# A change to a kernel

A Trainium2 kernel in Tile. Each change is traced through the code before it is run; then its result is given, and at the end why.

## The inputs

From the reference program:

~~~python
kernel_name = 'mk_conv_attn_hybrid_d2_conv_nhwc384_2615e8'
~~~

The reference program's inputs, by name, type and shape:

~~~text
x: float32 [4, 32, 32, 384]
L0_conv_w_q: float32 [384, 384]
L0_conv_b_q: float32 [384]
L0_conv_w_off0: float32 [3, 3, 64, 384]
L0_conv_b_off0: float32 [384]
L0_conv_ln_g: float32 [384]
L0_conv_ln_b: float32 [384]
L0_conv_w_offp: float32 [64, 2]
L0_conv_w_k: float32 [384, 384]
L0_conv_b_k: float32 [384]
L0_conv_w_v: float32 [384, 384]
L0_conv_b_v: float32 [384]
L0_conv_w_out: float32 [384, 384]
L0_conv_b_out: float32 [384]
L0_conv_rpe: float32 [63, 63, 6]
L1_attn_qkv_w: float32 [384, 1152]
L1_attn_qkv_b: float32 [1152]
L1_attn_proj_w: float32 [384, 384]
L1_attn_proj_b: float32 [384]
L1_attn_lambda_k1: float32 [12, 32]
L1_attn_lambda_v1: float32 [12, 32]
L1_attn_lambda_k2: float32 [12, 32]
L1_attn_lambda_v2: float32 [12, 32]
L1_ffn_gate_w: float32 [384, 4]
L1_ffn_gate_b: float32 [4]
L1_ffn_w1: float32 [4, 384, 1536]
L1_ffn_b1: float32 [4, 1536]
L1_ffn_w2: float32 [4, 1536, 384]
L1_ffn_b2: float32 [4, 384]
~~~

## The kernel

This version passes the check below. Parts that the changes do not touch are left out, as marked.

~~~python
import math
from contextlib import ExitStack
import numpy as np
import concourse.bass as bass
import concourse.tile as tile
from concourse import mybir
from concourse.masks import make_identity
from concourse._compat import with_exitstack
F32 = mybir.dt.float32
I32 = mybir.dt.int32
AF = mybir.ActivationFunctionType
ALU = mybir.AluOpType
AX = mybir.AxisListType
PSUM = bass.MemoryType.PSUM
DRAM = bass.MemoryType.DRAM
P = 128
B, HI, WI, NC = 4, 32, 32, 384
N = HI * WI
NB = N // P
CK = NC // P
G, GC = 6, 64
# ... lines 22 to 27 left out
WIN = 33
WROWS = 33
H1, D1 = 12, 32
E_N, HID = 4, 1536
# ... lines 32 to 35 left out
N_BLK = sum(p[2] for p in PHASES)
def bc(ap, axis, n):
    dims = [list(d) for d in ap.ap]
    dims.insert(axis, [0, n])
    return bass.AP(ap.tensor, ap.offset, dims)
# ... lines 41 to 49 left out
):
    nc = tc.nc
    ctx.enter_context(nc.allow_non_contiguous_dma(reason="images and small vectors"))
    dram = ctx.enter_context(tc.tile_pool(name="dram", bufs=1, space=DRAM))
    const = ctx.enter_context(tc.tile_pool(name="const", bufs=1))
    out_t = out.rearrange("b h w c -> b (h w) c")
    out_r = out.rearrange("b h w c -> (b h w) c")
    xs_in = x.rearrange("b h w c -> b (h w) c")
    ident = const.tile([P, P], F32, tag="ident", name="ident")
# ... lines 59 to 61 left out
    BK, BV, BQ, BO = CK, 2 * CK, 3 * CK, 4 * CK
    B1 = BO + G
    NROW = B1 + E_N * HC
    cols = const.tile([P, NROW], F32, tag="cols", name="cols")
    ab_ctx = ExitStack()
    ab = ab_ctx.enter_context(tc.tile_pool(name="ab", bufs=1, side="right"))
    bw = [ab.tile([P, NB, G, 4], F32, tag=f"bw{b}", name=f"bw{b}") for b in range(B)]
    widx = [ab.tile([P, NB, G], I32, tag=f"widx{b}", name=f"widx{b}") for b in range(B)]
    q_d = [dram.tile([CK, P, N], F32, tag=f"q_d{b}", name=f"q_d{b}") for b in range(B)]
    k_d = [dram.tile([CK, P, N], F32, tag=f"k_d{b}", name=f"k_d{b}") for b in range(B)]
    v_d = [dram.tile([N, NC], F32, tag=f"v_d{b}", name=f"v_d{b}") for b in range(B)]
    img = [dram.tile([G * NPIX, 2 * GC], F32, tag=f"img{b}", name=f"img{b}") for b in range(B)]
    x1_d = [dram.tile([N, NC], F32, tag=f"x1_d{b}", name=f"x1_d{b}") for b in range(B)]
# ... lines 75 to 92 left out
    with tc.tile_pool(name="a_w", bufs=1) as aw, tc.tile_pool(name="a_1", bufs=1) as a1, tc.tile_pool(
        name="a_2", bufs=2
    ) as a2, tc.tile_pool(name="a_s", bufs=2) as asm, tc.tile_pool(
        name="a_mm", bufs=4, space=PSUM
    ) as pmm, tc.tile_pool(name="a_tr", bufs=2, space=PSUM) as ptr, tc.tile_pool(
        name="a_st", bufs=2, space=PSUM
    ) as pst:
# ... lines 100 to 105 left out
        for at, src, n in (
            (0, b_q, CK),
            (BK, b_k, CK),
            (BV, b_v, CK),
            (BQ, qkv_b[0:NC], CK),
        ):
# ... lines 112 to 128 left out
        for g in range(G):
            r0 = (g % 2) * GC
# ... lines 131 to 215 left out
        def front(b):
            xt = xin[b]
            inv = 1.0 / (N * (NC // 32))
            def group_mean(src, name):
                ps = pst.tile([P, 512], F32, tag="st", name=f"ps_{name}")
                for k in range(NB):
                    r0 = 32 * (k % 4)
# ... lines 223 to 229 left out
                ps = pst.tile([P, 512], F32, tag="st", name=f"ps2_{name}")
# ... lines 231 to 243 left out
                t = a2.tile([P, NB // 2, NC], F32, tag="half", bufs=1, name=f"sq{b}_{f}")
# ... lines 245 to 247 left out
            va = group_mean(lambda k: sq[k // 4][:, k % 4, :], f"gvar{b}")
            r = rstd_of(asm, va, 1e-5, [P, 32], f"grstd{b}")
            nc.vector.tensor_tensor(by_group(xn), by_group(xn), of_group(r), ALU.mult)
            yield
            xnT = a1.tile([P, CK, N], F32, tag="T", name=f"xnT{b}")
            for k0 in range(0, NB, 4):
                transposed(xnT[:, :, k0 * P : (k0 + 4) * P], xn[:, k0 : k0 + 4, :], f"xn{b}_{k0}")
            yield
            qpad = a1.tile([P, CK, WP, WP], F32, tag="qpad", name=f"qpad{b}")
            nc.gpsimd.memset(qpad, 0.0)
            for c in range(CK):
                for f in range(2):
                    ps = pmm.tile([P, 512], F32, tag="mm", name=f"psq{b}_{c}_{f}")
                    for cc in range(CK):
                        nc.tensor.matmul(
                            ps,
# ... lines 264 to 268 left out
                    nc.scalar.activation(
                        qpad[:, c, 1 + 16 * f : 17 + 16 * f, 1 : WP - 1],
                        ps.rearrange("p (y x) -> p y x", x=WI),
                        AF.Identity,
                        bias=cols[:, c : c + 1],
                    )
                    qt = a2.tile([P, 512], F32, tag="kt", name=f"qt{b}_{c}_{f}")
                    nc.scalar.activation(qt, ps, AF.Identity, bias=cols[:, c : c + 1])
                    nc.sync.dma_start(q_d[b][c][:, f * 512 : (f + 1) * 512], qt)
                yield
            iv = image(b).rearrange("g y x e c -> y x e g c")
            for k in range(NB):
                for r4 in range(4):
                    for e in range(2):
                        nc.sync.dma_start(
                            iv[1 + 4 * k + r4 - e, 1 : WP - 1, e, :, :],
                            xn[32 * r4 : 32 * r4 + 32, k, :].rearrange("p (g c) -> p g c", c=GC),
                        )
            yield
            o = a1.tile([P, NB, NC], F32, tag="o", name=f"o{b}")
            oh = o.rearrange("p (f j) c -> p j f c", f=2)
            for c in range(CK):
                ps = [pmm.tile([P, 512], F32, tag="mm", name=f"pso{b}_{c}_{s}") for s in range(2)]
                for t in range(9):
                    dy, dx = divmod(t, 3)
                    for s in range(2):
                        half = slice(s * GC, (s + 1) * GC)
                        for f in range(2):
                            nc.tensor.matmul(
                                ps[s][f * GC : (f + 1) * GC, :],
                                wc[half, t, c, :],
                                qpad[half, c, 16 * f + dy : 16 * f + dy + 16, dx : dx + WI],
# ... lines 301 to 303 left out
                yield
                for s in range(2):
                    at = BO + 2 * c + s
                    oT = a2.tile([P, 512], F32, tag="oT", name=f"oT{b}_{c}_{s}")
                    nc.scalar.activation(oT, ps[s], AF.Identity, bias=cols[:, at : at + 1])
                    pt = ptr.tile([P, 512], F32, tag="tr", name=f"pt_o{b}_{c}_{s}")
                    for j in range(4):
                        nc.tensor.transpose(
                            pt[:, j * P : (j + 1) * P], oT[:, j * P : (j + 1) * P], ident
                        )
                    c0 = c * P + s * GC
                    nc.scalar.copy(
                        oh[:, :, :, c0 : c0 + GC], pt.rearrange("p (j f c) -> p j f c", j=4, f=2)
                    )
                yield
            mv = asm.tile([P, NB, 2], F32, tag="mv", name=f"omv{b}")
            for k in range(NB):
                st = asm.tile([P, 6], F32, tag="bn", name=f"obn{b}_{k}")
                nc.vector.bn_stats(st, o[:, k, :])
                nc.vector.bn_aggr(mv[:, k, :], st)
            normed[b] = o, mv
        def tail(b):
# ... lines 326 to 329 left out
            for k in range(NB):
                nc.scalar.activation(
                    o[:, k, :], o[:, k, :], AF.Identity, scale=r[:, k : k + 1], bias=mr[:, k : k + 1]
                )
            nc.vector.tensor_tensor(o, o, bc(lng[:, :], 1, NB), ALU.mult)
            nc.vector.tensor_tensor(o, o, bc(lnb[:, :], 1, NB), ALU.add)
            nc.scalar.activation(o, o, AF.Gelu)
            yield
            off = asm.tile([P, NB, G, 2], F32, tag="off", name=f"off{b}")
            for t in range(2):
                for f in range(2):
                    blocks = slice(4 * f, 4 * f + 4)
                    pr = a2.tile([P, NB // 2, NC], F32, tag="half", bufs=1, name=f"pr{b}_{t}_{f}")
                    nc.vector.tensor_tensor(
                        pr.rearrange("p k (g c) -> p (k g) c", c=GC),
                        o[:, blocks, :].rearrange("p k (g c) -> p (k g) c", c=GC),
                        bc(wp[:, :, t], 1, NB // 2 * G),
                        ALU.mult,
                    )
                    nc.vector.tensor_reduce(
                        off[:, blocks, :, t], pr.rearrange("p k (g c) -> p k g c", c=GC), AX.X, ALU.add
                    )
            yield
            nc.scalar.activation(off, off, AF.Tanh)
            pos = asm.tile([P, NB, G, 2], F32, tag="pos", name=f"pos{b}")
            nc.vector.tensor_scalar(pos, off, HI / 2.0, None, ALU.mult)
            nc.vector.tensor_tensor(pos, pos, bc(ref[:, :, :], 2, G), ALU.add)
# ... lines 357 to 364 left out
            nc.vector.tensor_scalar(w, pos, 0.5, None, ALU.add)
# ... lines 366 to 383 left out
            nc.vector.tensor_tensor(ad, ad, bc(base[:, 0, :], 1, NB), ALU.add)
# ... lines 385 to 387 left out
            nc.vector.tensor_scalar(s, pos, -1.0, 1.0, ALU.mult, ALU.add)
# ... lines 389 to 392 left out
            for t, at in ((1, 0), (0, 2)):
                nc.vector.tensor_scalar(bw[b][:, :, :, at], s[:, :, :, t], -1.0, 1.0, ALU.mult, ALU.add)
                nc.vector.tensor_copy(bw[b][:, :, :, at + 1], s[:, :, :, t])
# ... lines 396 to 398 left out
            nc.vector.tensor_tensor(ad, ad, bc(base[:, 1, :], 1, NB), ALU.add)
            nc.vector.tensor_copy(widx[b], ad)
            img_b = img[b][:, :]
            for f in range(2):
                xs = a2.tile([P, NB // 2, NC], F32, tag="xs", name=f"xs{b}_{f}")
                for k4 in range(4):
                    k = 4 * f + k4
                    ga = a2.tile([P, G, 2, 2 * GC], F32, tag="ga", name=f"ga{b}_{k}")
                    for g in range(G):
                        nc.gpsimd.indirect_dma_start(
# ... lines 409 to 411 left out
                            in_offset=bass.IndirectOffsetOnAxis(ap=pidx[:, k, g : g + 1], axis=0),
                        )
                    nc.vector.tensor_tensor(
                        ga.rearrange("p g s (e c) -> p (g s e) c", c=GC),
                        ga.rearrange("p g s (e c) -> p (g s e) c", c=GC),
                        bc(w4[:, k].rearrange("p g s e -> p (g s e)"), 2, GC),
                        ALU.mult,
                    )
                    d = a2.tile([P, G, 2 * GC], F32, tag="d", name=f"d{b}_{k}")
                    nc.vector.tensor_tensor(d, ga[:, :, 0, :], ga[:, :, 1, :], ALU.add)
                    xk = xs[:, k4, :].rearrange("p (g c) -> p g c", c=GC)
                    nc.vector.tensor_tensor(xk, d[:, :, :GC], d[:, :, GC:], ALU.add)
                    yield
                xsT = a2.tile([P, CK, 512], F32, tag="xsT", name=f"xsT{b}_{f}")
                transposed(xsT, xs, f"xs{b}_{f}")
                for c in range(CK):
                    ps = pmm.tile([P, 512], F32, tag="mm", name=f"psk{b}_{c}_{f}")
                    for cc in range(CK):
                        nc.tensor.matmul(
                            ps,
# ... lines 432 to 436 left out
                    kt = a2.tile([P, 512], F32, tag="kt", name=f"kt{b}_{c}_{f}")
                    nc.scalar.activation(
                        kt, ps, AF.Identity, scale=GC**-0.5, bias=cols[:, BK + c : BK + c + 1]
                    )
                    nc.sync.dma_start(k_d[b][c][:, f * 512 : (f + 1) * 512], kt)
                for k4 in range(4):
                    k = 4 * f + k4
                    ps = pmm.tile([P, 512], F32, tag="mm", name=f"psv{b}_{k}")
                    for cc in range(CK):
                        nc.tensor.matmul(
                            ps[:, :NC],
                            xsT[:, cc, k4 * P : (k4 + 1) * P],
                            wv[:, cc, :],
                            start=(cc == 0),
                            stop=(cc == CK - 1),
                        )
                    vt = a2.tile([P, NC], F32, tag="vt", name=f"vt{b}_{k}")
                    nc.scalar.copy(vt, ps[:, :NC])
                    nc.sync.dma_start(v_d[b][k * P : (k + 1) * P, :], vt)
                yield
        normed = {}
        for b in range(B + 1):
            ahead = front(b) if b < B else iter(())
            behind = tail(b - 1) if b > 0 else iter(())
            left = True
            while left:
                left = False
                for part in (ahead, ahead, behind):
                    left = next(part, part) is not part or left
    early_ctx = ExitStack()
    early = early_ctx.enter_context(tc.tile_pool(name="early", bufs=1))
    x0 = early.tile([P, NB, NC], F32, tag="x0", name="xr0")
    qkvw = early.tile([P, CK, 3 * NC], F32, tag="qkvw", name="qkvw")
    bkv = early.tile([P, 2 * NC], F32, tag="bkv", name="bkv")
    def load_early():
        nc.sync.dma_start(x0, x1_d[0].rearrange("(k p) c -> p k c", p=P))
        nc.sync.dma_start(qkvw, qkv_w.rearrange("(a p) d -> p a d", p=P))
# ... lines 474 to 480 stand in the diff
    ) as by, tc.tile_pool(name="b_ps", bufs=1, space=PSUM) as bps:
        wo = bwp.tile([P, CK, NC], F32, tag="wo", name="wo")
        nc.scalar.dma_start(wo, w_out.rearrange("(a p) d -> p a d", p=P))
        bo = bwp.tile([P, NC], F32, tag="bo", name="bo")
        row_bcast(bo, b_out)
        va = []
        for par in range(2):
            t = bwp.tile([P, NB, P], F32, tag=f"va{par}", name=f"va{par}")
            r0 = (1 - par) * GC
            nc.gpsimd.memset(t[:, :, r0 : r0 + GC], 1.0)
            va.append(t)
        table_ap = table[:, :]
# ... lines 493 to 499 stand in the diff
            nc.sync.dma_start(
# ... lines 501 to 522 stand in the diff
                        out_offset=None,
# ... lines 524 to 703 stand in the diff
    for b in range(1, B):
        t = xpool.tile([P, NB, NC], F32, tag=f"x{b}", name=f"xr{b}")
        xb.append(t)
    cw = early_ctx.enter_context(tc.tile_pool(name="c_w", bufs=1))
    projw = cw.tile([P, CK, NC], F32, tag="projw", name="projw")
    nc.sync.dma_start(projw, proj_w.rearrange("(a p) d -> p a d", p=P))
    bproj = cw.tile([P, NC], F32, tag="bproj", name="bproj")
    nc.sync.dma_start(bproj, bc(proj_b, 0, P))
    gm = cw.tile([P, CK, P], F32, tag="gm", name="gm")
    nc.sync.dma_start(gm, bc(c_gauss, 1, CK))
    lam = []
    for n, (lk, lv) in enumerate(((lam_k1, lam_v1), (lam_k2, lam_v2))):
        lt = []
        for src in (lk, lv):
            t = cw.tile([P, CK, D1], F32, tag=f"lam{len(lt)}", name=f"lam{n}_{len(lt)}")
            for c in range(CK):
                nc.sync.dma_start(t[:, c, :], bc(src[4 * c : 4 * c + 4, :], 1, D1))
            lt.append(t)
        nc.vector.tensor_tensor(lt[0], lt[0], lt[1], ALU.mult)
        s = cw.tile([P, CK], F32, tag=f"lams{n}", name=f"lams{n}")
        nc.vector.tensor_reduce(s, lt[0], AX.X, ALU.add)
        nc.scalar.activation(s, s, AF.Exp)
        lam.append(s)
    lf = cw.tile([P, CK], F32, tag="lf", name="lf")
    nc.vector.tensor_tensor(lf, lam[0], lam[1], ALU.subtract)
    lam_init = 0.8 - 0.6 * math.exp(-0.3 * (2 - 1))
    nc.vector.tensor_scalar(lf, lf, lam_init, None, ALU.add)
    nc.vector.tensor_scalar(lf, lf, -1.0, 1.0, ALU.mult, ALU.add)
    nc.vector.tensor_tensor(gm, gm, bc(lf[:, :], 2, P), ALU.mult)
    for b in range(1, B):
        nc.sync.dma_start(xb[b], x1_d[b].rearrange("(k p) c -> p k c", p=P))
    dw0 = ctx.enter_context(tc.tile_pool(name="d_w0", bufs=1, side="right"))
    ds0 = ctx.enter_context(tc.tile_pool(name="d_s0", bufs=1, side="right"))
    rt = ctx.enter_context(tc.tile_pool(name="rt", bufs=1, side="right"))
    tri = rt.tile([P, P], F32, tag="tri", name="tri")
    nc.gpsimd.affine_select(
        tri, ones, pattern=[[1, P]], compare_op=ALU.is_gt, fill=0.0, base=0, channel_multiplier=-1
# ... lines 741 to 748 left out
    for b in range(B):
        for s_ in range(2):
            for j in range(2):
                nc.vector.tensor_scalar(ent[b][:, :, s_, j], tok, float(b * N), None, ALU.add)
            nc.vector.memset(ent[b][:, :, s_, 3], 0.0)
    run = rt.tile([P, E_N], F32, tag="run", name="run")
    at = rt.tile([P, E_N], F32, tag="at", name="at")
    for e in range(E_N):
        nc.gpsimd.memset(run[:, e : e + 1], float(e * CAP))
        nc.gpsimd.memset(at[:, e : e + 1], float(e * CAP))
# ... lines 759 to 763 left out
    def apart(group, i_, reason):
        tc.declare_no_dep(i_.ins, group=group, reason=reason)
        tc.add_to_no_dep_group(group, i_.ins)
    blocks = [(b, size) for b, size, n in PHASES for _ in range(n)]
    SP = [mybir.EngineType.SP]
    def fetch(i, pool, small):
        b, size = blocks[i]
        why = "the table is made of clipped counts"
        e = nc.values_load(
            btab[0:1, i, 0:1], engines=SP, min_val=0, max_val=E_N - 1,
            skip_runtime_bounds_check_because=why,
        )
        r = nc.values_load(
            btab[0:1, i, 1:2], engines=SP, min_val=0, max_val=ROWS - size,
# ... lines 778 to 780 left out
        nc.sync.dma_start(
            en[:, : size // P, :], tab_d[bass.DynSlice(r, size), :].rearrange("(p k) c -> p k c", p=P)
# ... lines 783 to 786 left out
        for k in range(size // P):
            nc.gpsimd.indirect_dma_start(
                out=xr[:, k, :],
                out_offset=None,
                in_=tn_d[: (b + 1) * N, :],
                in_offset=bass.IndirectOffsetOnAxis(ap=ei[:, k, 0:1], axis=0),
            )
        t1 = pool.tile([P, CK, HID], F32, tag="w1", name=f"w1_{i}")
        nc.sync.dma_start(
            t1, w1[bass.DynSlice(e, 1)].rearrange("o (a p) d -> p (o a) d", p=P)
        )
        t2 = pool.tile([P, HC, NC], F32, tag="w2", name=f"w2_{i}")
        nc.sync.dma_start(
            t2, w2[bass.DynSlice(e, 1)].rearrange("o (a p) d -> p (o a) d", p=P)
        )
        c1_ = small.tile([P, HC], F32, tag="b1c", name=f"b1c{i}")
        nc.sync.dma_start(c1_, b1_d[bass.DynSlice(e, 1)].rearrange("o p a -> (o p) a"))
        r2 = small.tile([P, NC], F32, tag="b2r", name=f"b2r{i}")
        nc.sync.dma_start(r2, bc(b2[bass.DynSlice(e, 1)].rearrange("o c -> (o c)"), 0, P))
        return dict(size=size, en=en, ei=ei, xr=xr, w1=t1, w2=t2, b1=c1_, b2=r2)
    def turn(d, i, pool, dtr):
        d["xT"] = xT = pool.tile([P, CK, 512], F32, tag="dxT", name=f"d_xT{i}")
        for c in range(CK):
            pt = dtr.tile([P, 512], F32, tag="tr", name=f"e_tr{i}_{c}")
            for k in range(d["size"] // P):
                nc.tensor.transpose(
                    pt[:, k * P : (k + 1) * P], d["xr"][:, k, c * P : (c + 1) * P], ident
                )
            nc.vector.tensor_copy(xT[:, c, : d["size"]], pt[:, : d["size"]])
    def layer_norm(pool, small, b, name):
        mv = small.tile([P, NB, 2], F32, tag="mv", name=f"{name}mv{b}")
        for k in range(NB):
            st = small.tile([P, 6], F32, tag="bn", name=f"{name}bn{b}_{k}")
            nc.vector.bn_stats(st, xb[b][:, k, :])
            nc.vector.bn_aggr(mv[:, k, :], st)
        r = rstd_of(small, mv[:, :, 1], 1e-5, [P, NB], f"{name}r{b}")
        for k in range(NB):
# ... lines 824 to 827 left out
            yield k, t
    with tc.tile_pool(name="c_1", bufs=1) as c1, tc.tile_pool(name="c_2", bufs=2) as c2, tc.tile_pool(
        name="c_s", bufs=2
    ) as cs, tc.tile_pool(name="c_tr", bufs=2, space=PSUM) as ctr, tc.tile_pool(
        name="c_mm", bufs=4, space=PSUM
    ) as cmm, tc.tile_pool(name="c_a", bufs=1, space=PSUM) as ca, tc.tile_pool(
        name="c_g", bufs=1, space=PSUM
    ) as cg:
        def gate(b):
# ... lines 837 to 840 left out
            for k in range(NB):
                st = cs.tile([P, 6], F32, tag="bn", name=f"d_lnbn{b}_{k}")
                nc.vector.bn_stats(st, xb[b][:, k, :])
                nc.vector.bn_aggr(mv[:, k, :], st)
            r = rstd_of(cs, mv[:, :, 1], 1e-5, [P, NB], f"d_lnr{b}")
            for k in range(NB):
# ... lines 847 to 850 left out
                for c in range(CK):
                    nc.tensor.transpose(pt[:, c, :], tn[:, k, c * P : (c + 1) * P], ident)
                tT = c2.tile([P, CK, P], F32, tag="tT", name=f"d_tT{b}_{k}")
                nc.scalar.copy(tT, pt)
# ... lines 855 to 858 left out
                yield
            nc.sync.dma_start(tn_d[b * N : (b + 1) * N, :].rearrange("(k p) c -> p k c", p=P), tn)
            sc = cs.tile([P, NB, E_N], F32, tag="sc", name=f"sc{b}")
            nc.vector.tensor_tensor(sc, pg[:, 0], bc(gb[:, :], 1, NB), ALU.add)
            mx = cs.tile([P, NB], F32, tag="mx", name=f"mx{b}")
            nc.vector.tensor_reduce(mx, sc, AX.X, ALU.max)
            nc.vector.tensor_tensor(sc, sc, bc(mx[:, :], 2, E_N), ALU.subtract)
            nc.scalar.activation(sc, sc, AF.Exp)
            nc.vector.tensor_reduce(mx, sc, AX.X, ALU.add)
            nc.vector.reciprocal(mx, mx)
            nc.vector.tensor_tensor(sc, sc, bc(mx[:, :], 2, E_N), ALU.mult)
            cnt = cs.tile([P, NB, E_N], F32, tag="cnt", name=f"cnt{b}")
            gt = cs.tile([P, NB], F32, tag="gt", name=f"gt{b}")
            for e in range(E_N):
                first = True
                for j in range(E_N):
                    if j == e:
                        continue
                    dst = cnt[:, :, e] if first else gt
# ... lines 878 to 880 left out
                    if not first:
                        nc.vector.tensor_tensor(cnt[:, :, e], cnt[:, :, e], gt, ALU.add)
                    first = False
            yield
            nc.vector.tensor_scalar(cnt, cnt, 1.5, None, ALU.is_lt)
            nc.vector.tensor_tensor(sc, sc, cnt, ALU.mult)
            nc.vector.tensor_reduce(mx, sc, AX.X, ALU.add)
            nc.vector.tensor_scalar(mx, mx, 1e-9, None, ALU.add)
            nc.vector.reciprocal(mx, mx)
            nc.vector.tensor_tensor(sc, sc, bc(mx[:, :], 2, E_N), ALU.mult)
            yield
# ... lines 892 to 899 left out
            yield
# ... lines 901 to 908 left out
            for s_ in range(2):
# ... lines 910 to 912 left out
                nc.vector.tensor_reduce(sl, t, AX.X, ALU.add)
                si = cs.tile([P, NB], I32, tag=f"si{s_}", name=f"si{b}_{s_}")
                nc.vector.tensor_copy(si, sl)
                slots.append(si)
                t = cs.tile([P, NB, E_N], F32, tag="selt", name=f"selw{b}_{s_}")
                nc.vector.tensor_tensor(t, sel[:, s_], sc, ALU.mult)
                nc.vector.tensor_reduce(ent[b][:, :, s_, 2], t, AX.X, ALU.add)
            yield
            for k in range(NB):
                for s_ in range(2):
                    i_ = nc.gpsimd.indirect_dma_start(
                        out=tab_d[:, :],
                        out_offset=bass.IndirectOffsetOnAxis(ap=slots[s_][:, k : k + 1], axis=0),
# ... lines 926 to 931 left out
            for ph, size, n in PHASES:
                if ph == b:
                    last = i0 + n == N_BLK
# ... lines 935 to 980 left out
        def lin(b):
# ... lines 982 to 990 left out
            for k in range(NB):
                kv = c2.tile([P, 2 * NC], F32, tag="kv", name=f"kv{b}_{k}")
                for n in range(2):
                    ps = cmm.tile([P, 512], F32, tag="mm", name=f"c_kv{b}_{k}_{n}")
# ... lines 995 to 1011 left out
            for c in range(CK):
                for f in range(2):
                    ps = cmm.tile([P, 512], F32, tag="mm", name=f"c_q{b}_{c}_{f}")
# ... lines 1015 to 1044 left out
            for c in range(CK):
                for f in range(2):
                    ps = cmm.tile([P, 512], F32, tag="mm", name=f"c_o{b}_{c}_{f}")
# ... lines 1048 to 1052 left out
            for k in range(NB):
                ps = cmm.tile([P, 512], F32, tag="mm", name=f"c_y{b}_{k}")
# ... lines 1055 to 1065 left out
        def drain(*parts):
            left = True
            while left:
                left = False
                for part in parts:
                    left = next(part, part) is not part or left
        for b in range(B + 1):
# ... lines 1073 to 1077 left out
            if b == 1:
                first = fetch(0, dw0, ds0)
    early_ctx.close()
    with tc.tile_pool(name="d_w1", bufs=1) as dw1, tc.tile_pool(name="d_s1", bufs=1) as ds1, tc.tile_pool(
        name="d_2", bufs=2
    ) as d2p, tc.tile_pool(
        name="d_h", bufs=3
    ) as dh, tc.tile_pool(
        name="d_ph", bufs=2, space=PSUM
    ) as dph, tc.tile_pool(name="d_tr", bufs=2, space=PSUM) as dtr, tc.tile_pool(
        name="d_acc", bufs=1, space=PSUM
    ) as dacc:
# ... lines 1090 to 1106 left out
        for i in range(N_BLK):
# ... lines 1108 to 1145 left out
            for s_ in range(nk):
# ... lines 1147 to 1149 left out
                i_ = nc.gpsimd.indirect_dma_start(
# ... lines 1151 to 1175 left out
        for row, weight in ((k, 0.5 if odd else 1.0), (k + 1, 0.5 if odd else 0.0)):
# ... lines 1177 to 1184 left out
def kernel(**inputs):
# ... lines 1186 to 1190 left out
    for name, value in given.items():
        a = np.ascontiguousarray(value)
        arrays[f"in_{name}"] = a
        args.append(
            nc.dram_tensor(f"in_{name}", a.shape, mybir.dt.from_np(a.dtype), kind="ExternalInput").ap()
        )
    args.append(nc.dram_tensor("out_0", (B, HI, WI, NC), F32, kind="ExternalOutput").ap())
# ... lines 1198 to 1201 left out
~~~

## The check

Each version is built for the chip and then run in the instruction-level simulator with its race detector on. The run must end, and the outputs must be finite and agree with the reference within bounds. A version can fail by a data race, a semaphore race, a deadlock, NaN or inf, wrong values, a read of memory that it has not written, or a refusal by the build. The simulator fills memory that was never written with NaN and refuses most reads of bytes that still belong to an earlier tile. Tile gives a tile its slot at its first write; tiles of one tag take their slots in the order in which the code first writes them, while other ready work may be reordered; a deadlock over slots is found when the kernel is built. The race detector takes semaphore waits and drains, with what follows from them, as order. Queue order serves between TensorE's matmuls and transposes, except in the row-tile case below; on another engine it does not order a compute instruction's write after an earlier compute instruction's read, whatever the distance. It also counts as data races, when nothing orders them, two engines on one PSUM bank and 32-partition quadrant, reads included; two matmuls from different row tiles of one tiling mode into one bank and quadrant; and two Pool instructions in which different Q7 cores both read or both write the same 16 partitions, the cores being counted from each operand's start partition. A wait on an engine's compute instruction covers its earlier compute instructions. Most reads of SBUF or PSUM bytes last written under another tensor's name are refused, padding included.

## Change 1, to the kernel above

~~~diff
--- before.py
+++ after.py
@@ -474,7 +474,7 @@
         nc.sync.dma_start(bkv, bc(qkv_b[NC : 3 * NC], 0, P))
     with tc.tile_pool(name="b_w", bufs=1) as bwp, tc.tile_pool(name="b_qkv", bufs=2) as bq, tc.tile_pool(
         name="b_win", bufs=4
-    ) as bwin, tc.tile_pool(name="b_t", bufs=3) as bt, tc.tile_pool(name="b_o", bufs=3) as bo_, tc.tile_pool(
+    ) as bwin, tc.tile_pool(name="b_t", bufs=4) as bt, tc.tile_pool(name="b_o", bufs=4) as bo_, tc.tile_pool(
         name="b_s", bufs=6
     ) as bS, tc.tile_pool(name="b_m", bufs=2) as bm, tc.tile_pool(name="b_ao", bufs=1) as bao, tc.tile_pool(
         name="b_y", bufs=3
@@ -493,7 +493,23 @@
         units = [(b, h) for b in range(B) for h in range(G)]
         ao = {}
         heads = {}
-        ready = {}
+        HALF = [slice(e * GC, (e + 1) * GC) for e in range(2)]
+        FULL = [slice(f * 512, (f + 1) * 512) for f in range(2)]
+        SYNC = mybir.DependencyInfo(mybir.DependencyClass.Sync, mybir.DependencyReason.DATA)
+        token = bwp.tile([P, 2], F32, tag="token", name="token")
+        nc.vector.memset(token, 0.0)
+        KP = NB // 2
+        NP = KP * len(units)
+        def load_qk(u):
+            b, h = u
+            c, r0 = h // 2, (h % 2) * GC
+            q = bq.tile([P, N], F32, tag="q", name=f"q{b}_{h}")
+            k = bq.tile([P, NB, GC], F32, tag="k", name=f"k{b}_{h}")
+            ks = k_d[b][c][r0 : r0 + GC, :].rearrange("p (a e j) -> p a e j", e=2, j=GC)
+            for e in range(2):
+                nc.sync.dma_start(q[HALF[e], :], q_d[b][c][r0 : r0 + GC, :])
+                nc.sync.dma_start(k[HALF[e]], ks[:, :, 1 - e, :])
+            return q, k
         def load_v(u):
             b, h = u
             r0 = (h % 2) * GC
@@ -501,22 +517,13 @@
                 va[h % 2][:, :, r0 : r0 + GC],
                 v_d[b][:, h * GC : (h + 1) * GC].rearrange("(k p) c -> p k c", p=P),
             )
-        def lerp(u):
-            b, h = u
-            c, r0 = h // 2, (h % 2) * GC
-            q = bq.tile([P, N], F32, tag="q", name=f"q{b}_{h}")
-            k = bq.tile([P, NB // 2, P], F32, tag="k", name=f"k{b}_{h}")
-            ks = k_d[b][c][r0 : r0 + GC, :].rearrange("p (a e j) -> p a e j", e=2, j=P)
-            for e in range(2):
-                half = slice(e * GC, (e + 1) * GC)
-                nc.sync.dma_start(q[half, :], q_d[b][c][r0 : r0 + GC, :])
-                nc.sync.dma_start(k[half], ks[:, :, e, :])
-            S = []
-            m = None
-            for kp in range(NB // 2):
-                ts, os_ = [], []
+        wins, ts, os_, pss, Ss, turns = {}, {}, {}, {}, {}, {}
+        qk, ms, nms, pbss, pos, avs = {}, {}, {}, {}, {}, {}
+        def fetch_windows(p):
+            if p < NP:
+                b, h = units[p // KP]
                 for e in range(2):
-                    nb = 2 * kp + e
+                    nb = 2 * (p % KP) + e
                     win = bwin.tile([P, WROWS * WIN], F32, tag="win", name=f"win{b}_{h}_{nb}")
                     nc.gpsimd.indirect_dma_start(
                         out=win,
@@ -524,180 +531,285 @@
                         in_=table_ap,
                         in_offset=bass.IndirectOffsetOnAxis(ap=widx[b][:, nb, h : h + 1], axis=0),
                     )
-                    wt = [bw[b][:, nb, h, i : i + 1] for i in range(4)]
-                    t = bt.tile([P, HI, WIN], F32, tag="t", name=f"t{b}_{h}_{nb}")
-                    tf = t.rearrange("p y x -> p (y x)")
-                    nc.scalar.activation(tf, win[:, : HI * WIN], AF.Copy, scale=wt[0])
-                    nc.vector.scalar_tensor_tensor(tf, win[:, WIN:], wt[1], tf, ALU.mult, ALU.add)
-                    o = bo_.tile([P, HI, WI], F32, tag="o", name=f"o{b}_{h}_{nb}")
-                    nc.scalar.activation(o, t[:, :, 0:WI], AF.Copy, scale=wt[2])
-                    ts.append(t)
-                    os_.append(o.rearrange("p y x -> p (y x)"))
-                ps = [
-                    bps.tile([P, N], F32, tag=f"s{e}", name=f"ps{b}_{h}_{2 * kp + e}") for e in range(2)
-                ]
-                for f in range(2):
-                    cols_ = slice(f * 512, (f + 1) * 512)
-                    for e in range(2):
-                        half = slice(e * GC, (e + 1) * GC)
-                        nc.tensor.matmul(
-                            ps[e][:, cols_], k[half, kp, :], q[half, cols_], start=True, stop=False
-                        )
-                for e in range(2):
-                    for f in range(2):
-                        cols_ = slice(f * 512, (f + 1) * 512)
-                        nc.tensor.matmul(ps[e][:, cols_], ident, os_[e][:, cols_], start=False, stop=True)
-                st = bS.tile([P, 2, N], F32, tag="S", name=f"S{b}_{h}_{kp}")
+                    wins[p, e] = win
+        def weight(p, e, i):
+            b, h = units[p // KP]
+            return bw[b][:, 2 * (p % KP) + e, h, i : i + 1]
+        def upper(p, e):
+            if p < NP:
+                t = bt.tile([P, HI, WIN], F32, tag="t", name=f"t{p}_{e}")
+                nc.scalar.activation(
+                    t.rearrange("p y x -> p (y x)"), wins[p, e][:, : HI * WIN], AF.Copy,
+                    scale=weight(p, e, 0),
+                )
+                ts[p, e] = t
+        def lower(p, e):
+            if p < NP:
+                tf = ts[p, e].rearrange("p y x -> p (y x)")
+                nc.vector.scalar_tensor_tensor(
+                    tf, wins.pop((p, e))[:, WIN:], weight(p, e, 1), tf, ALU.mult, ALU.add
+                )
+        def left(p, e):
+            if p < NP:
+                o = bo_.tile([P, HI, WI], F32, tag="o", name=f"o{p}_{e}")
+                nc.scalar.activation(o, ts[p, e][:, :, 0:WI], AF.Copy, scale=weight(p, e, 2))
+                os_[p, e] = o.rearrange("p y x -> p (y x)")
+        def scores(p, step):
+            if p >= NP:
+                return
+            i, kp = divmod(p, KP)
+            if step == 0:
+                if kp == 0:
+                    qk[i] = load_qk(units[i])
+                pss[p] = bps.tile([P, 2, N], F32, tag="s", name=f"ps{p}")
+            q, k = qk[i]
+            ps = pss[p]
+            e, d = 1 - step, step
+            made = []
+            for f in range(2):
+                for r in range(2):
+                    made.append(nc.tensor.matmul(
+                        ps[HALF[1 - r], e, FULL[f]], k[HALF[r], 2 * kp + e, :], q[HALF[r], FULL[f]],
+                        start=(step == 0), stop=(step == 1),
+                    ))
+                for r in range(2):
+                    made.append(nc.tensor.matmul(
+                        ps[HALF[r], d, FULL[f]], ident[HALF[r], HALF[r]], os_[p, d][HALF[r], FULL[f]],
+                        start=(step == 0), stop=(step == 1),
+                    ))
+            if step == 0:
+                turns[p] = made
+            else:
+                for i_ in made:
+                    tc.add_manual_dep(i_.ins, turns[p].ins.name, SYNC, reason="second quarters")
+                del turns[p]
+        def turn_over(p):
+            if p < NP:
+                i_ = nc.scalar.copy(token[:, 1:2], token[:, 0:1])
+                for j_ in turns[p]:
+                    tc.add_manual_dep(i_.ins, j_.ins.name, SYNC, reason="first quarters")
+                turns[p] = i_
+        def right(p):
+            if p < NP:
+                ps = pss.pop(p)
+                st = bS.tile([P, 2, N], F32, tag="S", name=f"S{p}")
                 for e in range(2):
                     nc.vector.scalar_tensor_tensor(
                         st[:, e, :].rearrange("p (y x) -> p y x", x=WI),
-                        ts[e][:, :, 1:WIN],
-                        bw[b][:, 2 * kp + e, h, 3:4],
-                        ps[e].rearrange("p (y x) -> p y x", x=WI),
+                        ts.pop((p, e))[:, :, 1:WIN],
+                        weight(p, e, 3),
+                        ps[:, e, :].rearrange("p (y x) -> p y x", x=WI),
                         ALU.mult,
                         ALU.add,
                     )
-                S.append(st)
+                    del os_[p, e]
+                Ss[p] = st
+        def running(p):
+            if p < NP:
+                i, kp = divmod(p, KP)
                 if kp == 1:
-                    m = bm.tile([P, 2, N], F32, tag="m", name=f"m{b}_{h}")
-                    nc.vector.tensor_tensor(m, S[0], S[1], ALU.max)
-                elif kp > 1:
-                    nc.vector.tensor_tensor(m, m, S[kp], ALU.max)
-                if kp == NB // 2 - 1:
-                    nc.vector.tensor_tensor(m[:, 0, :], m[:, 0, :], m[:, 1, :], ALU.max)
-                    ready[u] = S, m
-                yield
-        def spread(ps, col):
-            for j in range(NB):
-                a = col[:, j : j + 1]
+                    ms[i] = bm.tile([P, 2, N], F32, tag="m", bufs=1, name=f"m{i}")
+                if kp:
+                    nc.vector.tensor_tensor(ms[i], Ss[p - 1] if kp == 1 else ms[i], Ss[p], ALU.max)
+                if kp == KP - 1:
+                    nc.vector.tensor_tensor(ms[i][:, 0, :], ms[i][:, 0, :], ms[i][:, 1, :], ALU.max)
+        def highest(i, part):
+            if i >= len(units):
+                return
+            if part == 0:
+                pm = bps.tile([P, NB, P], F32, tag="x", name=f"pm{i}")
+                m = ms.pop(i)
+                for j in range(NB):
+                    nc.tensor.transpose(pm[:, j, :], m[:, 0, j * P : (j + 1) * P], ident)
+                nms[i] = pm
+            else:
+                nm = bm.tile([P, NB], F32, tag="nm", name=f"nm{i}")
+                nc.vector.tensor_reduce(nm, nms[i], AX.X, ALU.max, negate=True)
+                nms[i] = nm
+        def spread(i, part):
+            if i >= len(units):
+                return
+            if part == 0:
+                col = nms.pop(i)
+                pb = bps.tile([P, N], F32, tag="x", name=f"pb{i}")
+                for j in range(NB):
+                    a = col[:, j : j + 1]
+                    nc.tensor.matmul(
+                        pb[:, j * P : (j + 1) * P],
+                        bass.AP(a.tensor, a.offset, [list(a.ap[0]), [0, P]]),
+                        ident,
+                        start=True,
+                        stop=True,
+                    )
+                pbss[i] = pb
+            else:
+                pbs = bm.tile([P, N], F32, tag="pbs", bufs=1, name=f"pbs{i}")
+                nc.scalar.copy(pbs, pbss[i])
+                pbss[i] = pbs
+        def minus(p):
+            if 0 <= p < NP:
+                nc.vector.tensor_tensor(Ss[p], Ss[p], bc(pbss[p // KP][:, :], 1, 2), ALU.add)
+        def weights_of(p):
+            if 0 <= p < NP:
+                nc.scalar.activation(Ss[p], Ss[p], AF.Exp)
+        def values(p, f):
+            if not 0 <= p < NP:
+                return
+            i, kp = divmod(p, KP)
+            h = units[i][1]
+            if kp == 0 and f == 0:
+                pos[i] = [bps.tile([P, 512], F32, tag=f"o{g}", name=f"po{i}_{g}") for g in range(2)]
+            for e in range(2):
                 nc.tensor.matmul(
-                    ps[:, j * P : (j + 1) * P],
-                    bass.AP(a.tensor, a.offset, [list(a.ap[0]), [0, P]]),
-                    ident,
-                    start=True,
-                    stop=True,
+                    pos[i][f],
+                    va[h % 2][:, 2 * kp + e, :],
+                    Ss[p][:, e, FULL[f]],
+                    start=(kp == 0 and e == 0),
+                    stop=(kp == KP - 1 and e == 1),
                 )
-        def highest(u):
-            b, h = u
-            m = ready[u][1]
-            pm = bps.tile([P, NB, P], F32, tag="x", name=f"pm{b}_{h}")
-            for j in range(NB):
-                nc.tensor.transpose(pm[:, j, :], m[:, 0, j * P : (j + 1) * P], ident)
-            nm = bm.tile([P, NB], F32, tag="nm", name=f"nm{b}_{h}")
-            nc.vector.tensor_reduce(nm, pm, AX.X, ALU.max, negate=True)
-            return nm
-        later = []
-        def one_later():
-            if later:
-                later.pop(0)()
-        def soft(u, nm):
-            b, h = u
-            S, _ = ready.pop(u)
-            pb = bps.tile([P, N], F32, tag="x", name=f"pb{b}_{h}")
-            spread(pb, nm)
-            pbs = bm.tile([P, N], F32, tag="pbs", bufs=1, name=f"pbs{b}_{h}")
-            nc.scalar.copy(pbs, pb)
-            yield
-            po = [bps.tile([P, 512], F32, tag=f"o{f}", name=f"po{b}_{h}_{f}") for f in range(2)]
-            for kp in range(NB // 2):
-                nc.vector.tensor_tensor(S[kp], S[kp], bc((pbs if kp else pb)[:, :], 1, 2), ALU.add)
-                nc.scalar.activation(S[kp], S[kp], AF.Exp)
-                for e in range(2):
-                    for f in range(2):
-                        nc.tensor.matmul(
-                            po[f],
-                            va[h % 2][:, 2 * kp + e, :],
-                            S[kp][:, e, f * 512 : (f + 1) * 512],
-                            start=(kp == 0 and e == 0),
-                            stop=(kp == NB // 2 - 1 and e == 1),
-                        )
-                if kp == NB // 2 - 1:
-                    av = by.tile([P, N], F32, tag="av", bufs=2, name=f"av{b}_{h}")
-                    for f in range(2):
-                        nc.scalar.copy(av[:, f * 512 : (f + 1) * 512], po[f])
-                    outputs(u, av)
-                yield
-        def outputs(u, av):
-            b, h = u
+            if f == 1:
+                del Ss[p]
+        def out_of(p):
+            i, kp = divmod(p, KP)
+            if 0 <= p < NP and kp == KP - 1:
+                avs[i] = av = by.tile([P, N], F32, tag="av", bufs=1, name=f"av{i}")
+                for f in range(2):
+                    nc.scalar.copy(av[:, FULL[f]], pos[i][f])
+                del pos[i]
+                if i + 2 < len(units):
+                    load_v(units[i + 2])
+        state = {}
+        def to_queries(i, part):
+            if not 0 <= i < len(units):
+                return
+            b, h = units[i]
             r0 = (h % 2) * GC
-            def scaled():
-                pr = bps.tile([P, NB, P], F32, tag="x", name=f"pr{b}_{h}")
+            if part == 0:
+                pr = bps.tile([P, NB, P], F32, tag="x", name=f"pr{i}")
+                av = avs.pop(i)
                 for j in range(NB):
                     nc.tensor.transpose(pr[:, j, :], av[:, j * P : (j + 1) * P], ident)
-                ri = bm.tile([P, NB], F32, tag="ri", name=f"ri{b}_{h}")
+                state["pr"] = pr
+            else:
+                pr = state.pop("pr")
+                ri = bm.tile([P, NB], F32, tag="ri", name=f"ri{i}")
                 nc.vector.reciprocal(ri, pr[:, :, GC - r0])
                 if h % 2 == 0:
                     heads[b] = bao.tile([P, NB, P], F32, tag="at", name=f"at{b}_{h}")
                 nc.vector.tensor_tensor(
                     heads[b][:, :, r0 : r0 + GC], pr[:, :, r0 : r0 + GC], bc(ri[:, :], 2, GC), ALU.mult
                 )
-            def turned():
+        waiting = []
+        def to_channels(i, part):
+            if not 0 <= i < len(units) or units[i][1] % 2 == 0:
+                return
+            b, h = units[i]
+            if part == 0:
+                pi = bps.tile([P, N], F32, tag="x", name=f"pi{i}")
+                for j in range(NB):
+                    nc.tensor.transpose(pi[:, j * P : (j + 1) * P], heads[b][:, j, :], ident)
+                state["pi"] = pi
+            else:
                 if h == 1:
-                    ao[b] = bao.tile([P, CK, N], F32, tag="ao", name=f"ao{b}")
-                at = heads[b]
-                pi = bps.tile([P, N], F32, tag="x", name=f"pi{b}_{h}")
-                for j in range(NB):
-                    nc.tensor.transpose(pi[:, j * P : (j + 1) * P], at[:, j, :], ident)
+                    ao[b] = bao.tile([P, CK, N], F32, tag="ao", bufs=2, name=f"ao{b}")
                 at_ = BV + h // 2
                 nc.scalar.activation(
-                    ao[b][:, h // 2, :], pi, AF.Identity, bias=cols[:, at_ : at_ + 1]
+                    ao[b][:, h // 2, :], state.pop("pi"), AF.Identity, bias=cols[:, at_ : at_ + 1]
                 )
-            def projected(j):
-                py = bps.tile([P, 2, 512], F32, tag="x", name=f"y{b}_{j}")
-                rows_ = slice(2 * j * P, (2 * j + 2) * P)
-                xk = by.tile([P, 2, NC], F32, tag="xk", bufs=2, name=f"xk{b}_{j}")
-                nc.sync.dma_start(xk, xs_in[b, rows_, :].rearrange("(k p) c -> p k c", p=P))
-                nc.gpsimd.tensor_tensor(xk, xk, bc(bo[:, :], 1, 2), ALU.add)
-                for i in range(2):
-                    k = 2 * j + i
-                    for c in range(CK):
-                        nc.tensor.matmul(
-                            py[:, i, :NC],
-                            ao[b][:, c, k * P : (k + 1) * P],
-                            wo[:, c, :],
-                            start=(c == 0),
-                            stop=(c == CK - 1),
-                        )
-                nc.vector.tensor_tensor(xk, py[:, :, :NC], xk, ALU.add)
-                nc.sync.dma_start(x1_d[b][rows_, :].rearrange("(k p) c -> p k c", p=P), xk)
-            later.append(scaled)
-            if h % 2:
-                later.append(turned)
-            if h == G - 1:
-                for j in range(NB // 2):
-                    later.append(lambda j=j: projected(j))
-        load_v(units[0])
-        load_v(units[1])
-        gens = {}
-        def scores(i):
-            if i < len(units):
-                if i not in gens:
-                    gens[i] = lerp(units[i])
-                next(gens[i], None)
-        for _ in range(NB // 2):
-            scores(0)
-        scores(1)
-        nm = highest(units[0])
-        for i, u in enumerate(units):
-            part = soft(u, nm)
-            next(part)
-            scores(i + 1)
-            for kp in range(NB // 2 - 1):
-                next(part)
-                one_later()
-                if kp < 2:
-                    scores(i + 1)
-                    one_later()
-            if i + 1 < len(units):
-                scores(i + 2)
-                nm = highest(units[i + 1])
-            next(part)
-            if i + 2 < len(units):
-                load_v(units[i + 2])
-            if i == 2 * G:
-                load_early()
-        while later:
-            one_later()
+                if h == G - 1:
+                    waiting.extend((b, k) for k in range(NB))
+        def project(part):
+            if part == 0:
+                if not waiting:
+                    return
+                b, k = waiting.pop(0)
+                xk = by.tile([P, NC], F32, tag="xk", bufs=3, name=f"xk{b}_{k}")
+                nc.sync.dma_start(xk, xs_in[b, k * P : (k + 1) * P, :])
+                nc.gpsimd.tensor_tensor(xk, xk, bo, ALU.add)
+                py = bps.tile([P, 512], F32, tag="x", name=f"y{b}_{k}")
+                for c in range(CK):
+                    nc.tensor.matmul(
+                        py[:, :NC],
+                        ao[b][:, c, k * P : (k + 1) * P],
+                        wo[:, c, :],
+                        start=(c == 0),
+                        stop=(c == CK - 1),
+                    )
+                state["y"] = b, k, xk, py
+            elif "y" in state:
+                b, k, xk, py = state.pop("y")
+                nc.vector.tensor_tensor(xk, py[:, :NC], xk, ALU.add)
+                nc.sync.dma_start(x1_d[b][k * P : (k + 1) * P, :], xk)
+        with tc.manual_schedule(
+            engines={mybir.EngineType.PE, mybir.EngineType.Activation, mybir.EngineType.DVE}
+        ):
+            load_v(units[0])
+            load_v(units[1])
+            for p in range(2):
+                fetch_windows(p)
+            for p in range(2):
+                for e in range(2):
+                    upper(p, e)
+                    lower(p, e)
+                    left(p, e)
+                fetch_windows(p + 2)
+            scores(0, 0)
+            turn_over(0)
+            scores(0, 1)
+            right(0)
+            for g in range(NP + 7):
+                i, kp = divmod(g, KP)
+                first, last = kp == 0, kp == KP - 1
+                values(g - 5, 0)
+                for e in range(2):
+                    upper(g + 2, e)
+                scores(g + 1, 0)
+                turn_over(g + 1)
+                if first:
+                    minus(g - 4)
+                    scores(g + 1, 1)
+                    values(g - 5, 1)
+                    for e in range(2):
+                        lower(g + 2, e)
+                        left(g + 2, e)
+                    out_of(g - 5)
+                    weights_of(g - 4)
+                    project(0)
+                else:
+                    running(g)
+                    if kp == 2:
+                        to_queries(i - 2, 1)
+                    else:
+                        project(1)
+                    values(g - 5, 1)
+                    if kp == 2:
+                        to_channels(i - 2, 0)
+                    for e in range(2):
+                        lower(g + 2, e)
+                        left(g + 2, e)
+                    if kp == 2:
+                        to_channels(i - 2, 1)
+                    if last:
+                        highest(i, 0)
+                        highest(i, 1)
+                    scores(g + 1, 1)
+                    minus(g - 4)
+                    weights_of(g - 4)
+                    if last:
+                        spread(i, 0)
+                        spread(i, 1)
+                    elif kp == 1:
+                        to_queries(i - 2, 0)
+                    else:
+                        project(0)
+                fetch_windows(g + 4)
+                right(g + 1)
+                if g == 2 * G * KP:
+                    load_early()
+            project(1)
+            while waiting:
+                project(0)
+                project(1)
     ab_ctx.close()
     xpool = early_ctx.enter_context(tc.tile_pool(name="x", bufs=1))
     xb = [x0]
~~~

### Trace

1. The hunks in order.
   - Pools: `b_t` 3→4, `b_o` 3→4.
   - Set-up: `ready` goes; `HALF`, `FULL`, `SYNC`, `token [P,2]`, `KP=4`, `NP=96` come. `load_qk` makes q and k, with k now `[P, NB, GC]`.
   - `lerp` becomes `fetch_windows`, `upper`, `lower`, `left`, `scores`, `turn_over`, `right`, `running`. PSUM tags s0 and s1 merge into `s [P,2,N]`; `m` has one buffer.
   - `highest`, `spread`, `soft`, `outputs`, `one_later` become `highest`, `spread`, `minus`, `weights_of`, `values`, `out_of`, `to_queries`, `to_channels`, `project`. `av` 2→1, `ao` 1→2, `xk` is halved with 3 buffers.
   - The driver is a loop over g = 0..102 under `manual_schedule` on PE, Activation and DVE; `load_early` is at g = 48.

2. PSUM space. `s` is 2×1024×4 = 8 KiB, 4 banks; `x` is 2; `o0` and `o1` are 1 each: 8 banks. Each FULL slice of 512 fp32 is one bank, so every matmul output fits one bank.

3. SBUF bytes per partition for what is printed: ab 3840; early 12288+13824+3072 = 29184; b_w 4608+1536+8192+8 = 14344; q and k 2×6144 = 12288; win 4×4356 = 17424; t 4×4224 = 16896; o 16384; S 49152; m, pbs, nm, ri 8192+4096+128 = 12416; ao and at 24576+4096 = 28672; av and xk 4096+4608 = 8704. The sum is 209304. `ident` and `cols` (66 columns) add 776: 210080 of about 212992. The old version held about 6.8 KiB less. Other const tiles may stand in the left-out lines, so the total stays open by some 2.8 KiB; nothing printed exceeds it.

4. Do the keys match their output rows? `ks[:, :, 1 - e, :]` goes to `k[HALF[e]]`, so row half r holds keys of half 1-r of each block. The matmul writes `ps[HALF[1 - r], e, ...]`. Both halves of q hold the same 64 channels. The 64×64 diagonal block of `ident` moves `os_[HALF[r]]` to `ps[HALF[r]]`. Values agree with the old form.

5. Is a bank and quadrant hit by two row tiles without order? Step 0: row tile r writes bank (1,f) on half 1-r, and bank (0,f) on half r. In each bank the two row tiles are on different quadrants. Step 1: row tile r writes bank (0,f) on half 1-r, which step 0 wrote from row tile 1-r. Queue order does not serve there. `turn_over` makes an ACT copy depend on every step 0 matmul by `SYNC`, and each step 1 matmul depends on that copy. Calls come as scores 0, turn_over, scores 1 before the loop and in every trip. Both calls name the earlier instruction second, so their direction is at least consistent. `SYNC` closes the pair.

6. Accumulation flags. Each bank and half gets one `start=True` in step 0 and one accumulating matmul in step 1. The Trainium skill's PSUM page says the clear covers the bank on the written quadrants only; the other half's start clears other quadrants. No partial sum is lost.

7. Next use of `s`. `scores(g+1, 0)` at g takes the slot after `right(g)` at the end of g-1. That DVE read of both halves needs the last step 1 matmuls, and a wait on the last covers the earlier ones. So row tiles of p and p+1 are ordered through DVE.

8. Could a fixed order wait for a slot freed later?
   - win: `fetch_windows(g+4)` follows `lower(g+2)`, and 4 slots hold two p.
   - t: `upper(g+2)` reuses t(g), whose last reader `right(g)` ran in g-1.
   - o: `left(g+2)` reuses o(g), last read by `scores(g, 1)` in g-1; in trips with kp≠0 it precedes `scores(g+1, 1)`, but that reads o(g+1), another pair of slots.
   - S: `right(g+1)` reuses S(g-5), and `values(g-5, 1)` has come earlier in g. Six is exactly enough.
   - m: made at kp 1; the previous one is last read by `highest` at kp 3.
   - pbs: unit i is written at kp 3 after `minus(g-4)`, the last reader of unit i-1.
   - o0/o1: `out_of` at kp 0 precedes the next unit's `values` at kp 1.
   - av: written at 4i+8, read at 4i+9, rewritten at 4i+12.
   No forward wait appears.

9. Tag x, one slot. kp 0 writes py; kp 1 reads it, then writes pr; kp 2 reads pr, writes and reads pi (odd heads), writes py; kp 3 reads py, then pm and pb are each written and read. Every reader precedes the next writer.

10. ao and the projections. Batch 0 is finished by `to_channels(5)` at g = 30; projections start at 30, 32, ..., 44 and the last add is at 45. `ao[1]` is first written at g = 38, while ao[0] is still to be read. Would that block? `bufs=2` gives it the other slot; ao[2] comes at 62. `load_early` at 48 follows all eight x1_d[0] stores in the code, so the DRAM read depends on them.

11. Delays. At g = 4i, `minus` takes unit i-1, whose pbs was made at 4i-1; at 4i+3 it takes that unit's last block. Running maxima read S(g) and S(g-1) at kp 1, three trips before any subtraction from them. Middle trip g = 49 (kp 1): values p=44, upper 51, scores 50, minus 45; all their inputs exist. va is reloaded for unit i+2 after the last `values` of unit i, and parity keeps unit i+1 on the other tile.

12. Tail. `values(95)` runs at g = 100, where kp = 0 and `out_of(95)` follows. g = 101 does `to_queries(23, 0)`, g = 102 its second part, both parts of `to_channels`, and `project(0)`. Then `project(1)` finishes the first block and the while loop the remaining seven blocks. Each `if p < NP` keeps dictionary lookups in range.

13. Operands and new bytes. `token` is wholly set by `nc.vector.memset` before ACT reads column 0; ACT writes only column 1. `right` has one PSUM input, as has `minus` none. GpSimd's add takes xk and bo, both SBUF. The ones half of va is still set by memset, so the reciprocal's column is written. Row tiles of 64 at partitions 0 and 64 are legal starts.

14. Weighing. The riskiest new access is the second-step accumulation by the opposite row tile; the `turn_over` copy with its `SYNC` edges closes it. What stays open is the unseen part of SBUF and the builder's handling of the manual edges. No printed line leads to a failure; a pass is expected.

Verdict before the run: it passes the check (chance of passing: 77 in 100).

### Result

The version passed the check. It also gave the right result on a Trainium2 chip.

## Why change 1 passed

A near version produced NaN or inf:

~~~text
NonfiniteError: x1_d3_98 has 393216 nan elements, 100%
~~~

From that version to this one:

~~~diff
--- before.py
+++ after.py
@@ -758,5 +758,5 @@
             scores(0, 1)
             right(0)
-            for g in range(NP + 6):
+            for g in range(NP + 7):
                 i, kp = divmod(g, KP)
                 first, last = kp == 0, kp == KP - 1
~~~

The fixed schedule runs several trips behind, so its loop must outlast the last block by enough trips; this is where it could most easily have broken. `values(g - 5, ...)` and `out_of(g - 5)` finish p = 95 at g = 100. `to_queries(23, 0)` follows at g = 101 (kp = 1). `to_queries(23, 1)` and both parts of `to_channels(23, ...)` come at g = 102 (kp = 2). Only that last call, for h = 5 of batch 3, runs `waiting.extend((b, k) for k in range(NB))`.

`for g in range(NP + 7):` ends at g = 102, so the list is filled. That trip's `project(0)` takes the first of eight blocks, and the code after the loop takes seven.

With `range(NP + 6)` the loop stops at g = 101 and batch 3 never enters `waiting`. `while waiting:` finds nothing, and no store into `x1_d[3]` is issued. The message fits exactly: `x1_d3_98` has 1024 × 384 = 393216 elements, 100% NaN. The rule comes from the check's description: the simulator fills memory that was never written with NaN. The trip count comes from the code.

The opposite row tiles of the two score steps are ordered by the `turn_over` copy and its `SYNC` edges; no run without them is shown here.

The trace in hindsight. Step 12 decided the near version's point: it ran g = 100, 101 and 102 and placed the last `to_channels` and `project(0)` in g = 102. Steps 5 and 8 closed the row-tile order and the slot order.

One figure in step 3 is false: "The old version held about 6.8 KiB less". The changes are +8320 (t, o), −8192 (m), −4096 (av), +12288 (ao), −1536 (xk) and +8 (token), or 6792 bytes, about 6.6 KiB. The total of 210080 stands.

The result settles both doubts left open in step 14: the left-out const tiles fit, and the builder took the manual edges. The pass on the chip is one reported result.

To carry over. When a loop is rewritten as a software pipeline with fixed lags, follow the last unit through every stage to its final store and check that the trip count includes the trip that queues the epilogue's work.
